# A change to a kernel

A Trainium2 kernel in raw Bass. Each change is traced through the code before it is run; then its result is given, and at the end why.

## The inputs

From the reference program:

~~~python
kernel_name = 'mk_early_fusion_embed_d1_tok_img256_r4_73974f'
~~~

The reference program's inputs, by name, type and shape:

~~~text
x: float32 [64, 64, 64, 3]
x_txt: int32 [64, 77]
L0_tok_fc0_w: float32 [3, 32]
L0_tok_fc0_b: float32 [32]
L0_tok_ln0_g: float32 [32]
L0_tok_ln0_b: float32 [32]
L0_tok_w1r: float32 [4, 32, 32, 12, 12]
L0_tok_w1i: float32 [4, 32, 32, 12, 12]
L0_tok_w2r: float32 [4, 32, 32, 12, 12]
L0_tok_w2i: float32 [4, 32, 32, 12, 12]
L0_tok_conv_w: float32 [4, 32, 32]
L0_tok_conv_b: float32 [4, 32]
L0_tok_ln_g: float32 [4, 32]
L0_tok_ln_b: float32 [4, 32]
L0_tok_fc1_w: float32 [32, 128]
L0_tok_fc1_b: float32 [128]
L0_tok_fc2_w: float32 [128, 64]
L0_tok_fc2_b: float32 [64]
L0_tok_fc3_w: float32 [64, 1]
L0_tok_fc3_b: float32 [1]
L0_txt_token_emb: float32 [8000, 64]
L0_txt_instr_emb: float32 [1024, 64]
L0_txt_arg_emb: float32 [1024, 64]
L0_txt_gamma: float32 [64]
L0_txt_beta: float32 [64]
L0_attn_W_qkv: float32 [192, 64]
L0_attn_W_proj: float32 [64, 64]
L0_attn_b_proj: float32 [64]
L0_attn_temperature: float32 [1]
L0_ffn_route_id: int32 [64]
L0_ffn_Wi: float32 [128, 64]
L0_ffn_bi: float32 [128]
L0_ffn_Wr: float32 [2, 16, 128, 128]
L0_ffn_br: float32 [2, 16, 128]
L0_ffn_Ws: float32 [2, 1, 128, 128]
L0_ffn_bs: float32 [2, 1, 128]
L0_ffn_Wo: float32 [64, 128]
L0_ffn_bo: float32 [64]
~~~

## The kernel

This version passes the check below. Parts that the changes do not touch are left out, as marked.

~~~python
import numpy as np
import concourse.bass as bass
from concourse import mybir
from contextlib import ExitStack, nullcontext
F32 = mybir.dt.float32
I32 = mybir.dt.int32
ALU = mybir.AluOpType
ACT = mybir.ActivationFunctionType
AX = mybir.AxisListType
IMGS, Y, X, C = 64, 64, 64, 32
PAIRS = IMGS // 2
KX, KYH = 12, 12
KY = 2 * KYH
MODES = KYH * KX
LAYERS = 4
CH = C // 2
STEM = 0
# ... lines 18 to 20 left out
TXT = 77
# ... lines 22 to 26 left out
def at_least(eng, sem, value):
    if isinstance(value, int) and value <= 0:
        return
    eng.wait_ge(sem, value)
def waits_apart(eng, passed):
    eng.sem_inc(passed, 1)
def couple(step, i, per, pairs=2):
# ... lines 34 to 36 left out
def each_step(eng, step, drain, per):
    couple(step, 0, per)
    couple(step, 1, per)
    with eng.Fori(2, COUPLES - 1) as i:
        couple(step, i, per)
    couple(step, COUPLES - 1, per)
    couple(step, COUPLES, per, drain)
def behind(i, p, j, lag, per):
    n, j = divmod(per * p + j - lag, per)
    i, p = i + n // 2, n % 2
    if isinstance(i, int) and not 0 <= i < COUPLES:
        return None
    return i, p, j
def token_network(nc, t, tokens):
    with ExitStack() as ctx:
        def sb(name, shape, dt=F32):
            return ctx.enter_context(nc.sbuf_tensor(name, shape, dt))
        def sem(name):
            return ctx.enter_context(nc.semaphore(name))
# ... lines 56 to 60 left out
        ho = [sb(f"ho{h}", [128, 8, 128]) for h in range(2)]
# ... lines 62 to 72 left out
        sums, root, inv, step = ([sb(f"{n}{h}", [128, 2, 16]) for h in range(2)] for n in ("sums", "root", "inv", "step"))
# ... lines 74 to 111 left out
        stem_gb = sb("stem_gb", [128, 4])
# ... lines 113 to 124 left out
        PAD = 64
        add = [a1[:, b, 0:PAD + TXT] for b in range(2)]
# ... lines 127 to 133 left out
        ps = ctx.enter_context(nc.psum_tensor("ps", [128, 8, 512], F32))
        def is_last(s):
            return isinstance(s, int) and s == LAYERS
        def main_ps(s, h, u):
            return ps[:, u if is_last(s) else 2 * h + u, :]
        def quad_ps(h):
            return ps[:, 0, 128 * h:128 * h + 128]
        def channel_ps(q):
            return ps[:, 1 + q, 0:256]
        t_mid, t_last = ps[:, 4, :], ps[:, 2, :]
        z_mid, z_last = [ps[:, 5 + c, :] for c in range(2)], [ps[:, 6 + c, 0:128] for c in range(2)]
        x_ps = ps[:, 6, 0:2 * MODES]
        a_ps = ps[:, 7, 0:8 * TRIG * 2]
        hx_ps = ps[:, 5, 0:256]
        xs_ps = ps[:, 6:8, 0:MODES]
        ax_ps, xk_ps = ps[:, 7, MODES:MODES + XCH * TRIG * 2], ps[:, 7, 512 - MODES:512]
        f1_ps, f2_ps, f3_ps = ps[:, 4:8, :], ps[:, 4:6, :], ps[:, 3, :]
# ... lines 151 to 175 left out
        t_ready = sem("t_ready")
        hc_ready = sem("hc_ready")
# ... lines 178 to 185 left out
        x_ready = sem("x_ready")
# ... lines 187 to 190 left out
        h_out = [sem(f"h_out{h}") for h in range(2)]
# ... lines 192 to 213 left out
        loads = [(wgram, t["fc0g"]), (pick, t["pick"]), (f0x, t["fc0x"]), (cb, t["conv_b"]), (cw, t["conv_w"]), (gbx, t["gbx"]), (lnp, t["lnp"]), (stem_gb, t["stem_gb"]),
# ... lines 215 to 223 left out
        def where(i, p, h, lag):
            c = behind(i, p, h, lag, 2)
            return c and (2 * c[0] + c[1], c[2])
# ... lines 227 to 254 left out
        def _(sp):
# ... lines 256 to 282 left out
            def store_h(s, g, h):
                sp.wait_ge(hc_ready, 4 * rank(s, g) + 2 * h + 2)
                waits_apart(sp, passed)
                sp.dma_start(h_half(g, h), ho[h][:].rearrange("p a n -> p (a n)")).then_inc(h_out[h], 16)
# ... lines 287 to 289 left out
            def stem_step(i, p, h):
                g = 2 * i + p
                if behind(i, p, h, 0, 2):
                    if p == 0 and h == 0:
                        load_w(0, i)
                    if h == 1 and (nxt := behind(i, p, 0, -4, 2)):
# ... lines 296 to 298 left out
                if h == 0 and not (isinstance(i, int) and g == 0) and behind(i, p, h, 0, 2) and (nxt := behind(i, p, h, -2, 2)):
# ... lines 300 to 302 left out
                if c := where(i, p, h, 3):
                    store_h(0, *c)
            each_step(sp, stem_step, 2, 2)
# ... lines 306 to 308 left out
            def between(s, final):
                for h in range(2):
                    sp.wait_ge(h_out[h], 16 * PAIRS * s)
# ... lines 312 to 322 left out
            def layer_pass(s):
                between(s, False)
                def step(i, p, h):
                    g = 2 * i + p
                    if p == 0 and h == 0 and behind(i, p, h, 0, 2):
                        load_w(s, i)
                    if nxt := where(i, p, h, -2):
# ... lines 330 to 332 left out
                    if h == 1 and behind(i, p, h, 0, 2) and (nxt := where(i, p, 0, -4)):
# ... lines 334 to 336 left out
                    if h == 0:
                        for lag in (3, 2):
                            if c := where(i, p, h, lag):
                                store_h(s, *c)
                each_step(sp, step, 2, 2)
            def last_pass(s):
                between(s, True)
                def step(i, p, h):
                    g = 2 * i + p
                    if behind(i, p, h, 0, 2) and (nxt := where(i, p, h, -4)):
# ... lines 347 to 353 left out
                    if h == 0 and (c := behind(i, p, 1, 4, 2)):
# ... lines 355 to 370 left out
                each_step(sp, step, 2, 2)
# ... lines 372 to 378 left out
        def _(pe):
            pe.wait_ge(const_in, NCONST)
            pe.wait_ge(consts_ready, CONSTS)
            def keep_awake(bank, columns, count):
                for _ in range(count):
                    if columns > 128:
                        moving = ident[:].unsqueeze(1).to_broadcast([128, columns // 128, 128])
                    else:
                        moving = ident[:, 0:columns]
                    nc.tensor.matmul(bank[:, 0:columns], ident[:], moving, start=True, stop=True)
# ... lines 389 to 434 left out
            def i1(s, g, first, end):
                if first == 0:
                    pe.wait_ge(gt_ready, rank(s, g) - PAIRS + 1)
                    pe.wait_ge(x_ready, PAIRS * s if isinstance(g, int) and g < 3 else rank(s, g) - 2)
# ... lines 439 to 452 left out
            def turn(s, b, g, h, k):
                n = 4 * rank(s, g) + 2 * h
                pe.wait_ge(hp_ready, n + 2)
                pe.wait_ge(hc_ready, n + k)
# ... lines 457 to 459 left out
                last.then_inc(t_ready, 1)
            def turn_last(g, h, k):
                n = 4 * rank(LAYERS, g) + 2 * h
                pe.wait_ge(norm_ready, n + 2)
                pe.wait_ge(hc_ready, n + k)
# ... lines 465 to 467 left out
                last.then_inc(t_ready, 1)
# ... lines 469 to 477 left out
                                                    hp[b][:, u, 8 * j + k].rearrange("p v r -> p (v r)"),
                                                    d1[:, a].rearrange("p x s -> p (x s)"),
                                                    start=True, stop=True, tile_position=(0, row))
                last.then_inc(a_psr, 1)
            def f2(s, b, g, m):
                if m == 0:
                    pe.wait_ge(a_ready, 4 * rank(s, g) + 4)
                    at_least(pe, x_ready, rank(s, g))
                for a in range(6):
                    for c in range(2):
                        o = KY * (6 * m + a)
                        last = nc.tensor.matmul(x_ps[64 * c:64 * c + 64, o:o + KY],
                                                asb[b][:, KX * m + 2 * a + c].rearrange("y c s -> y (c s)"),
                                                cy[:], start=True, stop=True, tile_position=(0, 64 * c))
                if m == 1:
                    last.then_inc(x_psr, 1)
            def turn_x(b, g, h):
                pe.wait_ge(norm_ready, 4 * g + 2 * h + 2)
                at_least(pe, hx_ready, 2 * g + h)
                for r in range(8):
                    q, a = divmod(r, 2)
                    last = nc.tensor.matmul(hx_ps[32 * q:32 * q + 16, 128 * a:128 * a + 128],
                                            hx[b].rearrange("p u k v r -> p (u k v) r")[:, :, 8 * h + r], ident[:],
                                            start=True, stop=True, tile_position=(0, 32 * q))
                last.then_inc(hx_psr, 1)
            def channels_out(g, h):
                pe.wait_ge(hx_ready, 2 * g + h + 1)
                at_least(pe, hc_ready, 4 * g + 2 * h)
                for q in range(4):
                    k = slice(32 * q, 32 * q + 32)
                    last = nc.tensor.matmul(channel_ps(q), f0x[k, 0, :], hxT[h][k], start=True, stop=True, tile_position=(32 * q, 0))
                    if q % 2:
                        last.then_inc(t_ready, 1)
            def f1_x(b, g):
                pe.wait_ge(norm_ready, 4 * g + 4)
                at_least(pe, xk_ready, g)
                for k in range(XCH):
                    for a in range(2):
                        for u in range(2):
                            row = 64 * a + 32 * u
                            last = nc.tensor.matmul(ax_ps[row:row + 32, 2 * TRIG * k:2 * TRIG * k + 2 * TRIG],
                                                    hx[b][:, u, k].rearrange("p v r -> p (v r)"),
                                                    d1[:, a].rearrange("p x s -> p (x s)"),
                                                    start=True, stop=True, tile_position=(0, row))
                last.then_inc(a_psr, 1)
            def f2_x(g):
                pe.wait_ge(a_ready, g + 1)
                at_least(pe, x_ready, g)
                for a in range(6):
                    for m in range(2):
                        for c in range(2):
                            row = 64 * m + 32 * c
                            last = nc.tensor.matmul(xk_ps[row:row + 2 * XCH, KY * a:KY * a + KY],
                                                    asx[:, KX * m + 2 * a + c].rearrange("y k s -> y (k s)"),
                                                    cy[:], start=True, stop=True, tile_position=(0, row))
                last.then_inc(xk_psr, 1)
            def modes_out(g):
                pe.wait_ge(xk_ready, g + 1)
                at_least(pe, x_ready, g)
                pe.wait_ge(a_ready, min(g + 2, PAIRS) if isinstance(g, int) else g + 2)
                for m in range(2):
                    k = slice(64 * m, 64 * m + 32 + 2 * XCH)
                    last = nc.tensor.matmul(xs_ps[:, m, :], f0x[k, 1, :], xk[k], start=True, stop=True, tile_position=(64 * m, 0))
                last.then_inc(x_psr, 1)
            def stem():
# ... lines 543 to 552 stand in the diff
                        f1_x(c[1], 2 * c[0] + c[1])
                    if c := behind(i, p, h, 2, 2):
# ... lines 555 to 563 stand in the diff
                    return nullcontext() if isinstance(g, int) else pe.If(g >= 2)
                def where_next(g):
                    return nullcontext() if isinstance(g, int) else pe.If(g < PAIRS - 1)
                def step(g):
                    edge = isinstance(g, int)
                    here = not edge or g < PAIRS
                    old, older = not edge or 1 <= g <= PAIRS, not edge or g >= 2
                    if here:
                        conv(s, 0, g, 0)
                    drain = edge and g == PAIRS
                    if older:
                        with where_older(g):
                            turn(s, 0, g - 2, 1, 1)
                            f2(s, 0, g - 2, 0)
                    if drain:
                        keep_awake(z_mid[0], 256, 1)
                    if old:
                        turn(s, 0, g - 1, 0, 0)
                    if older:
                        with where_older(g):
                            f2(s, 0, g - 2, 1)
                    if drain:
                        keep_awake(z_mid[0], 256, 1)
                    if old:
                        turn(s, 0, g - 1, 0, 1)
                    if drain:
                        keep_awake(z_mid[0], 512, 1)
                    if here:
                        widen(s, 0, g, 1)
                    if old:
                        f1(s, 0, g - 1, 0)
                    if here:
                        conv(s, 0, g, 1)
                    for j, piece in enumerate(((0, 6), (6, 11), (11, 16))):
                        if here:
                            with where_next(g):
                                i1(s, g + 1, *piece)
                        if drain:
                            keep_awake(z_mid[0], 128, 2)
                        if old and j == 2:
                            turn(s, 0, g - 1, 1, 0)
                        if old:
                            f1(s, 0, g - 1, j + 1)
                    if edge and g == 0:
                        keep_awake(ps[:, 7, :], 512, 3)
                    if edge and g == PAIRS + 1:
                        keep_awake(z_mid[0], 256, 1)
                    if not edge or g < PAIRS - 1:
                        with where_next(g):
                            widen(s, 0, g + 1, 0)
                widen(s, 0, 0, 0)
                step(0)
                with pe.Fori(1, PAIRS) as g:
                    step(g)
                step(PAIRS)
                step(PAIRS + 1)
            def mix(s):
                before = KY // 2 * (s - 1)
                pe.wait_ge(x_ready, PAIRS * s)
                pe.wait_ge(w_cent, COUPLES * s)
                pe.wait_ge(hc_ready, 4 * PAIRS * s)
                waits_apart(pe, passed)
                for e in range(KY // 2):
                    if e >= 4:
# ... lines 628 to 630 left out
                    for a in range(6):
                        for j in range(2):
                            for b in range(2):
                                k, mode = slice(64 * b, 64 * b + 64), KY * a + 2 * e + j
                                last = nc.tensor.matmul(
                                    ps[64 * j:64 * j + 64, 2 * (e % 4) + b, 64 * a:64 * a + 64],
# ... lines 637 to 641 left out
                keep_awake(ps[:, 0, :], 512, 6)
# ... lines 643 to 645 left out
            def fc1_rows(g, h, k):
                n = 4 * g + 2 * h + k
                pe.wait_ge(hc_ready, 4 * PAIRS * LAYERS + n + 1)
                at_least(pe, a2_ready, n)
                pe.wait_ge(zl_ready, batches_before(g, h, k))
                for y in range(4):
                    rows = slice(32 * y, 32 * y + 32)
                    last = nc.tensor.matmul(f1_ps[:, y, :], fc1[rows],
                                            ho[h][rows, 4 * k:4 * k + 4, :].rearrange("c a n -> c (a n)"),
# ... lines 655 to 678 left out
            def last_pass(s):
                def step(i, p, h):
                    g = 2 * i + p
                    heads, c, nxt = where(i, p, h, 2), where(i, p, h, 1), where(i, p, h, -2)
                    for k in range(2):
                        if heads:
                            fc1_rows(*heads, k)
                        if k == 0 and behind(i, p, h, 0, 2):
                            widen(s, p, g, h)
                            conv(s, p, g, h)
                        if k == 1 and (d := where(i, p, h, 3)):
# ... lines 690 to 696 left out
                each_step(pe, step, 2, 2)
# ... lines 698 to 711 left out
        def _(act):
# ... lines 713 to 721 left out
                    dst = sq[u][:, 0:C, :].rearrange("p (v c) n -> p v (c n)", v=2)
                nc.scalar.activation(dst, main_ps(s, h, u).rearrange("p (v n) -> p v n", v=2), ACT.Square
                                     ).then_inc(sq_ready, 1)
            def gelu(s, g, h, u):
                if u == 0 and h == 0:
                    act.wait_ge(a_psr, 4 * rank(s, g))
                if u == 0 and h == 1:
                    act.wait_ge(t_ready, 4 * rank(s, g))
                act.wait_ge(zt_ready, 4 * (rank(s, g) - PAIRS) + 2 * h + u + 1)
                nc.scalar.activation(hp_unit(0, h, u), zt[h][:, u].rearrange("p (n r) -> p n r", r=8), ACT.Gelu
                                     ).then_inc(hp_ready, 1)
            def hc_copy(s, g, h, k):
                if k == 0:
                    at_least(act, h_out[h], 16 * rank(s, g))
                act.wait_ge(t_ready, 4 * rank(s, g) + 2 * h + k + 1)
                dst = ho[h][:, 4 * k:4 * k + 4].rearrange("p a n -> p (a n)")
                if s is STEM:
                    src = ps[:, 1 + 2 * k:3 + 2 * k, 0:256]
                    nc.scalar.activation(dst.rearrange("p (q n) -> p q n", q=2), src, ACT.Identity, bias=stem_gb[:, 1:2], scale=stem_gb[:, 0:1]
                                         ).then_inc(hc_ready, 1)
                else:
                    nc.scalar.copy(dst, t_mid).then_inc(hc_ready, 1)
            def stem_root(g, h):
                act.wait_ge(var_ready, 4 * g + 2 * h + 2)
                nc.scalar.activation(root[h][:], sums[h][:], ACT.Sqrt).then_inc(root_ready, 1)
            def affine(g, h, k):
                act.wait_ge(t_ready, 4 * rank(LAYERS, g) + 2 * h + k + 1)
                nc.scalar.activation(ho[h][:, 4 * k:4 * k + 4].rearrange("p a n -> p (a n)"), t_last, ACT.Identity,
                                     bias=lnp[:, 1:2], scale=lnp[:, 0:1]).then_inc(hc_ready, 1)
            def a_copy(s, b, g, j):
                act.wait_ge(a_psr, 4 * rank(s, g) + j + 1)
                nc.scalar.copy(asb[b][:, :, 8 * j:8 * j + 8, :].rearrange("p x g s -> p g x s"),
                               a_ps.rearrange("p (g x s) -> p g x s", g=8, s=2)).then_inc(a_ready, 1)
            def z_copy(s, g):
                act.wait_ge(z_psr, rank(s, g) - PAIRS + 1)
                nc.scalar.copy(z_part(zb[0], CH, CH), z_mid[1][0:64 + 2 * TRIG].rearrange("k (c e n) -> k c e n", c=CH, e=2)
                               ).then_inc(zb_ready[1], 1)
            def x_copy(s, g):
                act.wait_ge(x_psr, rank(s, g) + 1)
                dst = xsb[:, :, bass.ds(2 * g, 2)]
                if s is STEM:
                    nc.scalar.activation(dst, xs_ps.rearrange("p m k -> p k m"), ACT.Copy, scale=stem_gb[:, 2:3]).then_inc(x_ready, 1)
                else:
                    nc.scalar.copy(dst, x_ps.rearrange("p (m k) -> p k m", m=2)).then_inc(x_ready, 1)
            def coefficients(s, g, n):
                if n == 0:
                    act.wait_ge(gt_in[0], 96 * (rank(s, g) - PAIRS + 1))
                dst, src = gt[0][:, :, :, n, :], gin[:, :, n].rearrange("k m a c -> k c m a")
                if n == 0:
                    nc.scalar.copy(dst, src)
                else:
                    nc.scalar.activation(dst, src, ACT.Copy, scale=side[:]).then_inc(gt_ready, 1)
            def hx_copy(g, h):
                act.wait_ge(hx_psr, 2 * g + h + 1)
                at_least(act, t_ready, 4 * g + 2 * h - 2)
                nc.scalar.copy(hxT[h], hx_ps).then_inc(hx_ready, 1)
            def ax_copy(g):
                act.wait_ge(a_psr, g + 1)
                at_least(act, xk_psr, g)
                nc.scalar.copy(asx.rearrange("p x k s -> p k x s"), ax_ps.rearrange("p (k x s) -> p k x s", k=XCH, s=2)
                               ).then_inc(a_ready, 1)
            def xk_copy(g):
                act.wait_ge(xk_psr, g + 1)
                at_least(act, x_psr, g)
                nc.scalar.copy(xk, xk_ps).then_inc(xk_ready, 1)
# ... lines 787 to 797 stand in the diff
                    if c := where(i, p, h, 2):
# ... lines 799 to 807 stand in the diff
                def even(i, p):
                    here, old, older, nxt = (where(i, p, 0, lag) for lag in (0, 2, 4, -2))
                    if here:
                        square(s, here[0], 0, 0)
                    if older:
                        hc_copy(s, older[0], 1, 1)
                    if here:
                        square(s, here[0], 0, 1)
                    if old:
                        gelu(s, old[0], 1, 0)
                        hc_copy(s, old[0], 0, 0)
                    if here and nxt:
                        coefficients(s, nxt[0], 0)
                    if old:
                        gelu(s, old[0], 1, 1)
                        hc_copy(s, old[0], 0, 1)
                    if older:
                        x_copy(s, older[0])
                    if here and nxt:
                        coefficients(s, nxt[0], 1)
                def odd(i, p):
                    here, old, nxt = (where(i, p, 0, lag) for lag in (0, 2, -2))
                    if old:
                        a_copy(s, 0, old[0], 0)
                    if here:
                        square(s, here[0], 1, 0)
                        square(s, here[0], 1, 1)
                    if old:
                        a_copy(s, 0, old[0], 1)
                        a_copy(s, 0, old[0], 2)
                    if nxt:
                        z_copy(s, nxt[0])
                    if old:
                        hc_copy(s, old[0], 1, 0)
                        a_copy(s, 0, old[0], 3)
                    if here:
                        gelu(s, here[0], 0, 0)
                        gelu(s, here[0], 0, 1)
                each_step(act, lambda i, p, h: odd(i, p) if h else even(i, p), 2, 2)
            def mix(s):
                for e in range(KY // 2):
                    stored(act, s, e)
                    act.wait_ge(mix_ready, KY // 2 * (s - 1) + e + 1)
                    nc.scalar.copy(gs[e % ROWBUFS][:, :, 1], by_group(ps[:, 2 * (e % 4) + 1, 0:KX * C])).then_inc(gs_ready[1], 1)
                    if e > 0:
                        store_rows(act, s, e - 1, 1)
                store_rows(act, s, KY // 2 - 1, 1)
                all_stored(act, s)
                load_rows(act, 0, 0, 1)
            def conv_weights(s):
                act.wait_ge(main_ready, 2 * PAIRS * s)
                nc.scalar.copy(cwl[:], cw[:, bass.ds(s - 1, 1)].rearrange("p a n -> p (a n)")).then_inc(cw_ready, 1)
            def gelu1(g, h, k):
                act.wait_ge(f1_psr, 4 * g + 2 * h + k + 1)
                for u in range(2):
                    nc.scalar.activation(a1[:, 2 * u:2 * u + 2, :], f1_ps[:, 2 * u:2 * u + 2, :], ACT.Gelu, bias=fc1b[:]
                                         ).then_inc(a1_ready, 1)
            def gelu2(g, h, k):
                act.wait_ge(f2_psr, 4 * g + 2 * h + k + 1)
                at_least(act, f3_psr, 2 * g + h - 1)
                nc.scalar.activation(a2h[h][k][:], f2_ps, ACT.Gelu, bias=fc2b[:]).then_inc(a2_ready, 1)
            def last_pass(s):
                def step(i, p, h):
                    heads, c = where(i, p, h, 2), where(i, p, h, 1)
                    for k in range(2):
                        if heads:
                            gelu1(*heads, k)
                        if k == 0 and behind(i, p, h, 0, 2):
# ... lines 876 to 881 left out
                each_step(act, step, 2, 2)
# ... lines 883 to 894 left out
            for h in range(2):
                act.wait_ge(h_out[h], 16 * PAIRS * LAYERS)
            last_pass(LAYERS)
        @block.vector
        def _(dve):
            def text_rows():
# ... lines 901 to 908 left out
                link(*[v.memset(tile, 0.0) for tile in (*add, *top)], v.memset(idx[:], 0), v.memset(tmhalf[:], -0.5))
                dve.wait_ge(txt_in, 48)
                link(v.tensor_scalar(add[0][:, PAD + 1:], state[:, 0:TXT - 1], 5.0, None, ALU.is_equal))
                link(v.tensor_tensor(top[0][:, PAD:], add[0][:, PAD:], pos, ALU.mult))
                b = 0
                for d in (1, 2, 4, 8, 16, 32, 64):
                    link(v.tensor_tensor(add[1 - b][:, PAD:], add[b][:, PAD:], add[b][:, PAD - d:PAD - d + TXT], ALU.add),
# ... lines 916 to 918 left out
                for half in range(2):
                    k, r, w = TH * half, slice(64 * half, 64 * half + 64), TH if half == 0 else TXT - TH
                    for m, src in enumerate((state[r, k:k + w], add[b][r, PAD + k:PAD + k + w], args[r, k:k + w])):
# ... lines 922 to 930 left out
            def text_sum():
                v, wide, link = nc.vector, [128, TH, 64], chained(0)
                dve.wait_ge(gathered, 16 * 3 * TH)
                for rows in (rows1, rows2):
                    link(*[v.tensor_tensor(emb[:, piece], emb[:, piece], tile, ALU.add) for piece, tile in rows])
                link(v.tensor_reduce(tstat[:], emb[:], axis=AX.X, op=ALU.add))
                link(v.tensor_scalar(tstat[:], tstat[:], 1.0 / 64, None, ALU.mult))
                link(v.tensor_tensor(emb[:], emb[:], tstat[:].unsqueeze(2).to_broadcast(wide), ALU.subtract))
            def text_squares():
                v, link = nc.vector, chained(TNORM - 8)
                link(*[v.tensor_tensor(tile, emb[:, piece], emb[:, piece], ALU.mult) for piece, tile in rows1])
                link(*[v.tensor_reduce(tstat[:, piece], tile, axis=AX.X, op=ALU.add) for piece, tile in rows1])
                link(v.tensor_scalar(tstat[:], tstat[:], 1.0 / 64, EPS, ALU.mult, ALU.add))
            def text_end(n):
                v, wide = nc.vector, [128, TH, 64]
                if n == 0:
                    dve.wait_ge(trstd_ready, 1)
                    v.tensor_tensor(emb[:], emb[:], tstat[:].unsqueeze(2).to_broadcast(wide), ALU.mult).then_inc(tnorm, 1)
                if n == 1:
                    dve.wait_ge(tnorm, TNORM - 2)
                    v.tensor_tensor(emb[:], emb[:], txt_gb[:, 0:1, :].to_broadcast(wide), ALU.mult).then_inc(tnorm, 1)
                if n == 2:
                    dve.wait_ge(tnorm, TNORM - 1)
                    v.tensor_tensor(emb[:], emb[:], txt_gb[:, 1:2, :].to_broadcast(wide), ALU.add).then_inc(tnorm, 1)
# ... lines 955 to 962 left out
            for n, (tile, mean, shape) in enumerate(small):
                nc.vector.tensor_reduce(mean, tile, axis=AX.X, op=ALU.add).then_inc(small_step, 1)
                dve.wait_ge(small_step, 2 * n + 1)
                nc.vector.tensor_scalar(mean, mean, 1.0 / C, None, ALU.mult).then_inc(small_step, 1)
# ... lines 967 to 971 left out
            nc.vector.tensor_tensor(gprod[:], wgram[:, 1:1 + XCH], wgram[:, 0:1].to_broadcast([128, XCH, C]), ALU.mult
                                    ).then_inc(small_step, 1)
            dve.wait_ge(small_step, steps + 1)
            nc.vector.tensor_reduce(gram[:], gprod[:], axis=AX.X, op=ALU.add).then_inc(small_step, 1)
            dve.wait_ge(small_step, steps + 2)
            nc.vector.tensor_tensor(gram[:], gram[:], pick[:, 32:32 + XCH], ALU.add).then_inc(small_step, 1)
            dve.wait_ge(small_step, steps + 3)
            wide = [128, 2, XCH, 16]
            nc.vector.tensor_tensor(quad[:], gram[:].unsqueeze(1).unsqueeze(3).to_broadcast(wide),
                                    pick[:, 0:32].rearrange("p (u n) -> p u n", u=2).unsqueeze(2).to_broadcast(wide), ALU.mult
# ... lines 982 to 988 left out
            nc.vector.tensor_scalar(stem_gb[:, 3:4], stem_gb[:, 3:4], float(Y * X), None, ALU.mult).then_inc(consts_ready, 1)
            for gain in (gbx[:, :, 0, :], lnp[:, 0:1], stem_gb[:, 0:1], stem_gb[:, 2:3]):
                nc.vector.tensor_scalar(gain, gain, float(np.sqrt(C)), None, ALU.mult).then_inc(consts_ready, 1)
            nc.vector.memset(ps[:, 4:8, :], 0.0).then_inc(consts_ready, 1)
            dve.wait_ge(consts_ready, CONSTS - 1)
            nc.vector.tensor_scalar(cb[:], cb[:], float(Y * X), None, ALU.mult).then_inc(consts_ready, 1)
            dve.wait_ge(consts_ready, CONSTS)
            def reduce(s, g, h, u):
# ... lines 997 to 1003 left out
                nc.vector.tensor_reduce(dst, src, axis=AX.X, op=ALU.add).then_inc(var_ready, 1)
            def normalise(s, g, h, u):
                n = 4 * rank(s, g) + 2 * h + u
                dve.wait_ge(rstd_ready, n + 1)
                if is_last(s):
                    dve.wait_ge(t_ready, 2 * (2 * rank(s, g) + h) - 2)
# ... lines 1010 to 1015 left out
                nc.vector.tensor_tensor(by_px(zt[h][:, u]), by_px(main_ps(s, h, u)), scale, ALU.mult).then_inc(norm_ready, 1)
            def by_input(tile, h):
                return tile.rearrange("p u k v r -> p u (k v) r")[:, :, :, 8 * h:8 * h + 8]
            def quad_form(i, p, h):
# ... lines 1020 to 1024 left out
                nc.vector.tensor_tensor(prod[h][:].rearrange("p u k (v r) -> p u (k v) r", v=2),
                                        quad_ps(h).rearrange("p (u k r) -> p u k r", u=2, r=8), by_input(xp[p], h), ALU.mult
                                        ).then_inc(prod_ready, 1)
                dve.wait_ge(prod_ready, q + 1)
                at_least(dve, root_ready, q - 1)
                nc.vector.tensor_reduce(sums[h][:], prod[h][:].rearrange("p u k n -> p u n k"), axis=AX.X, op=ALU.add
                                        ).then_inc(var_ready, 1)
                dve.wait_ge(var_ready, 2 * q + 1)
                nc.vector.tensor_scalar(sums[h][:], sums[h][:], C * EPS, None, ALU.max).then_inc(var_ready, 1)
            def stem_scale(g, h):
                q = 2 * g + h
                v = nc.vector
                dve.wait_ge(root_ready, q + 1)
                v.reciprocal(inv[h][:], root[h][:]).then_inc(newton, 1)
                dve.wait_ge(newton, 4 * q + 1)
                v.tensor_tensor(step[h][:], inv[h][:], inv[h][:], ALU.mult).then_inc(newton, 1)
                dve.wait_ge(newton, 4 * q + 2)
                v.scalar_tensor_tensor(step[h][:], step[h][:], -0.5, sums[h][:], ALU.mult, ALU.mult).then_inc(newton, 1)
                dve.wait_ge(newton, 4 * q + 3)
                v.scalar_tensor_tensor(inv[h][:], step[h][:], 1.5, inv[h][:], ALU.add, ALU.mult).then_inc(newton, 1)
            def stem_normalise(i, p, h):
                g = 2 * i + p
                dve.wait_ge(newton, 4 * (2 * g + h) + 4)
                if h == 0:
                    at_least(dve, a_psr, g - 1)
                    at_least(dve, hx_psr, 2 * (g - 1))
                for u in range(2):
                    part = (slice(None), u, slice(None), slice(None), slice(8 * h, 8 * h + 8))
                    nc.vector.tensor_tensor(hx[p][part], xp[p][part],
                                            inv[h][:, u].rearrange("p (v r) -> p v r", v=2).unsqueeze(1)
                                            .to_broadcast([128, XCH, 2, 8]), ALU.mult).then_inc(norm_ready, 1)
            def channels(s, which):
                return gbx[:, bass.ds(s, 1), which, :].rearrange("p a c -> p (a c)")
            def gain(s, g, h, u):
                z = zt[h][:, u].rearrange("p (c n) -> p c n", c=C)
                dve.wait_ge(norm_ready, 4 * rank(s, g) + 2 * h + u + 1)
                nc.vector.tensor_tensor(z, z, channels(s, 0).unsqueeze(2).to_broadcast([128, C, 16]), ALU.mult
                                        ).then_inc(gain_ready, 1)
            def bias(s, g, h, u):
                z = zt[h][:, u].rearrange("p (c n) -> p c n", c=C)
                dve.wait_ge(gain_ready, 4 * rank(s, g) + 2 * h + u + 1)
                nc.vector.tensor_tensor(z, z, channels(s, 1).unsqueeze(2).to_broadcast([128, C, 16]), ALU.add
                                        ).then_inc(zt_ready, 1)
            def z_copy(s, g):
                dve.wait_ge(z_psr, rank(s, g) - PAIRS + 1)
                nc.vector.tensor_copy(z_part(zb[0], 0, CH), z_mid[0][0:64 + 2 * TRIG].rearrange("k (c e n) -> k c e n", c=CH, e=2)
                                      ).then_inc(zb_ready[0], 1)
            def z_copy_last(b, g, h, e):
                dve.wait_ge(zl_psr, 4 * g + 2 * h + e + 1)
                for c in range(2):
                    nc.vector.tensor_copy(z_part_last(zb[b], CH * c + 8 * h + 4 * e, 4),
                                          z_last[c][0:64 + 2 * TRIG].rearrange("k (c n r) -> k c n r", c=4, r=8)
                                          ).then_inc(zl_ready, 1)
            def coefficients(b, g):
                dve.wait_ge(gt_in[b], 48 * (g - b) + 96 + 96 * (LAYERS - 1) * PAIRS * (1 - b))
                for n in range(2):
                    dst, src = gt[b][:, :, :, n, :], gin[:, :, n].rearrange("k m a c -> k c m a")
                    if n == 0:
                        nc.vector.tensor_copy(dst, src)
                    else:
                        nc.vector.tensor_scalar(dst, src, side[:], None, ALU.mult).then_inc(gt_ready, 1)
            def w_sum(s, i):
                dve.wait_ge(w_in, 16 * (COUPLES * s + i + 1))
                if not (isinstance(i, int) and i == 0 and s is STEM):
# ... lines 1089 to 1100 stand in the diff
                        stem_normalise(*old)
                    if p == 0 and h == 1 and here:
                        w_sum(STEM, i)
                for i in range(2):
                    couple(step, i, 2)
                text_rows()
                with dve.Fori(2, COUPLES) as i:
                    couple(step, i, 2)
                couple(step, COUPLES, 2, 3)
            def layer(s):
                def even(i, p):
                    here, old = where(i, p, 0, 0), where(i, p, 0, 1)
                    if old:
                        normalise(s, *old, 0)
                        gain(s, *old, 0)
                        bias(s, *old, 0)
                    if here:
                        reduce(s, *here, 0)
                    if old:
                        normalise(s, *old, 1)
                        gain(s, *old, 1)
                        bias(s, *old, 1)
                    if here:
                        reduce(s, *here, 1)
                def odd(i, p):
                    here, old = where(i, p, 1, 0), where(i, p, 1, 1)
                    if old:
                        normalise(s, *old, 0)
                        gain(s, *old, 0)
                        bias(s, *old, 0)
                    if here:
                        reduce(s, *here, 0)
                    if old:
                        normalise(s, *old, 1)
                    if here:
                        reduce(s, *here, 1)
                    if old:
                        gain(s, *old, 1)
                    if nxt := where(i, p, 0, -2):
                        z_copy(s, nxt[0])
                    if old:
                        bias(s, *old, 1)
                    if here and p == 0:
                        w_sum(s, i)
                each_step(dve, lambda i, p, h: odd(i, p) if h else even(i, p), 2, 2)
            def last_pass(s):
                def step(i, p, h):
                    c, nxt = where(i, p, h, 1), where(i, p, h, -2)
                    if c:
                        normalise(s, *c, 0)
                        normalise(s, *c, 1)
                    if behind(i, p, h, 0, 2):
                        reduce(s, 2 * i + p, h, 0)
                    if nxt:
                        z_copy_last(1 - p, *nxt, 0)
                    if behind(i, p, h, 0, 2):
                        reduce(s, 2 * i + p, h, 1)
                    if h == 1 and (soon := where(i, p, 0, -4)):
                        coefficients(p, soon[0])
                    if d := where(i, p, h, 3):
                        out_copy(*d, 1 - p if h else p)
                    if nxt:
                        z_copy_last(1 - p, *nxt, 1)
                    if isinstance(i, int) and i == 1 and p == 0:
# ... lines 1165 to 1167 left out
                each_step(dve, step, 2, 2)
            def out_copy(g, h, b):
# ... lines 1170 to 1172 left out
                nc.vector.tensor_scalar(hst[b][:, 512 * h:512 * h + 512], f3_ps, fc3b[:], None, ALU.add).then_inc(hst_ready, 1)
            def mix(s):
                for e in range(KY // 2):
                    stored(dve, s, e)
                    dve.wait_ge(mix_ready, KY // 2 * (s - 1) + e + 1)
                    copy = nc.vector.tensor_copy(gs[e % ROWBUFS][:, :, 0], by_group(ps[:, 2 * (e % 4), 0:KX * C]))
                    if e == 0:
# ... lines 1180 to 1182 left out
                        copy = nc.vector.tensor_tensor(dc, dc, cb[:, bass.ds(s - 1, 1), :]
                                                       .rearrange("p a (g c) -> p (a g) c", g=2), ALU.add)
                    copy.then_inc(gs_ready[0], 1)
            stem()
            dve.wait_ge(x_ready, PAIRS)
            nc.vector.tensor_scalar(xsb[:, 0, :], xsb[:, 0, :], stem_gb[:, 3:4], None, ALU.add).then_inc(dc_ready, 1)
# ... lines 1189 to 1204 left out
        def _(pool):
# ... lines 1206 to 1211 left out
            def w_centre(s, i):
                k = COUPLES * s + i
                chunk = wsb[:, bass.ds(i * WCH, WCH)]
                if s is STEM and isinstance(i, int) and i == 0:
# ... lines 1216 to 1218 left out
                nc.gpsimd.tensor_scalar(wmean[:], wmean[:], 1.0 / C, None, ALU.mult).then_inc(w_sub, 1)
# ... lines 1220 to 1224 left out
                nc.gpsimd.tensor_tensor(chunk[:, :, 0, :], chunk[:, :, 0, :], sgn[:].unsqueeze(2).to_broadcast([128, WCH, C]),
                                        ALU.mult).then_inc(w_cent, 1)
            def run_pass(s, final=False):
                def step(i, p, h):
                    if behind(i, p, h, 0, 2):
# ... lines 1230 to 1233 left out
                each_step(pool, step, 0, 2)
            def stem():
                paced = 4 * (COUPLES - 2)
                for i in range(COUPLES):
                    for j in range(4):
                        if j == 1:
                            w_centre(STEM, i)
# ... lines 1241 to 1270 left out
def attention_and_experts(nc, t, tokens, out):
    with ExitStack() as ctx:
        def sb(name, shape, dt=F32):
            return ctx.enter_context(nc.sbuf_tensor(name, shape, dt))
        def sem(name):
            return ctx.enter_context(nc.semaphore(name))
# ... lines 1277 to 1323 left out
        ps = ctx.enter_context(nc.psum_tensor("pst", [128, 8, 512], F32))
        s_ps = ps[:, 0:2, 0:4 * KEYS]
        p_ps = ps[0:KEYS, 2:4, :]
        o_ps = ps[:, 4, 0:3 * HEADS * (HD + 1)]
        fr_ps = [ps[:, 5, :], ps[:, 6, :]]
        ff_ps = ps[:, 7, :]
# ... lines 1330 to 1381 left out
        def at(i, p, b, lag):
            return behind(i, p, b, lag, 3)
# ... lines 1384 to 1386 left out
        def _(sp):
# ... lines 1388 to 1415 left out
            each_step(sp, step, 3, 3)
# ... lines 1417 to 1419 left out
        def _(pe):
# ... lines 1421 to 1554 left out
            each_step(pe, step, 2, 3)
        @block.scalar
        def _(act):
# ... lines 1558 to 1630 left out
            each_step(act, step, 2, 3)
        @block.vector
        def _(dve):
# ... lines 1634 to 1645 left out
            nc.vector.tensor_scalar(hmask[:], hmask[:], temp[:], None, ALU.mult).then_inc(t_setup, 1)
            def norm(x, n, sq, st, mu, va, chain, base, va_ready, g, free):
                wide = [128, 3, 64]
                nc.vector.tensor_reduce(st[:], x[:], axis=AX.X, op=ALU.add).then_inc(chain, 1)
                dve.wait_ge(chain, base + 4 * g + 1)
                nc.vector.tensor_scalar(mu[:], st[:], 1.0 / 64, None, ALU.mult).then_inc(chain, 1)
# ... lines 1652 to 1655 left out
                nc.vector.tensor_tensor(sq[:], n[:], n[:], ALU.mult).then_inc(chain, 1)
                dve.wait_ge(chain, base + 4 * g + 4)
                nc.vector.tensor_reduce(va[:], sq[:], axis=AX.X, op=ALU.add).then_inc(va_ready, 1)
            def norm_end(n, rs, rs_ready, n_ready, g):
                dve.wait_ge(rs_ready, 2 * g + 2)
                nc.vector.tensor_tensor(n[:], n[:], rs[:].unsqueeze(2).to_broadcast([128, 3, 64]), ALU.mult).then_inc(n_ready, 1)
# ... lines 1662 to 1668 left out
            def with_mask(i, p, b):
# ... lines 1670 to 1673 left out
                nc.vector.tensor_tensor(tile[:].rearrange("p (a h) k -> p a h k", a=2),
                                        s_ps.rearrange("p a (h k) -> p a h k", h=4),
                                        mask[:, b, :].unsqueeze(1).unsqueeze(1).to_broadcast([128, 2, 4, KEYS]),
                                        ALU.add).then_inc(sm_ready, 1)
# ... lines 1678 to 1683 left out
            def o_norm(i, p):
# ... lines 1685 to 1690 left out
                nc.vector.tensor_tensor(osb[:].rearrange("p b (h d) -> p (b h) d", h=HEADS),
                                        sums[:, :, 0:HD], rden[:].unsqueeze(2).to_broadcast([128, 3 * HEADS, HD]),
                                        ALU.mult).then_inc(osb_ready, 1)
            def residual(i, p):
# ... lines 1695 to 1698 left out
                nc.vector.tensor_tensor(h1[p][:], fr_ps[0][:, 0:192].rearrange("p (b d) -> p b d", b=3), xr[p][:], ALU.add
# ... lines 1700 to 1703 left out
            def weights(i, p):
                g = num(i, p)
                at_least(dve, y_psr, g - 1)
                for m in range(2):
                    e = dve.value_load(route[0:1, bass.ds(4 * i + 2 * p + m, 1)], min_val=0, max_val=EXPERTS - 1)
                    last = nc.vector.tensor_tensor(wc[p][:, :, m, :], wr[:, :, bass.ds(e, 1), :].rearrange("p l a n -> p l (a n)"),
                                                   ws[:], ALU.add)
                last.then_inc(wc_ready, 1)
            def final(i, p):
# ... lines 1713 to 1716 left out
                nc.vector.tensor_tensor(fin[p][:], ff_ps[:, 0:192].rearrange("p (b d) -> p b d", b=3), h1b[p][:], ALU.add
# ... lines 1718 to 1722 left out
            nc.vector.tensor_tensor(ws[:, :, 0:HID], ws[:, :, 0:HID], ident[:].unsqueeze(1).to_broadcast([128, 2, HID]), ALU.add
# ... lines 1724 to 1746 left out
            each_step(dve, step, 3, 3)
        @block.gpsimd
        def _(pool):
            pool.wait_ge(t_setup, 6)
            def power(va, rs, va_ready, rs_ready, i, p):
# ... lines 1752 to 1754 left out
                nc.gpsimd.tensor_scalar(va[:], va[:], 1.0 / 64, EPS, ALU.mult, ALU.add).then_inc(rs_ready, 1)
                pool.wait_ge(rs_ready, 2 * g + 1)
                nc.gpsimd.tensor_tensor(rs[:], va[:], mh[:], ALU.pow).then_inc(rs_ready, 1)
            def keys(i, p, m):
# ... lines 1759 to 1763 left out
                nc.gpsimd.tensor_tensor(km[p][:, m], kT[:, m:m + 1, :].to_broadcast(wide), hmask[:].unsqueeze(2).to_broadcast(wide),
                                        ALU.mult).then_inc(km_ready, 1)
# ... lines 1766 to 1770 left out
            def with_bias(i, p):
# ... lines 1772 to 1774 left out
                nc.gpsimd.tensor_tensor(h1b[p][:], h1[p][:], bo[:].unsqueeze(1).to_broadcast([128, 3, 64]), ALU.add
# ... lines 1776 to 1794 left out
            each_step(pool, step, 2, 3)
def layouts(inp):
# ... lines 1797 to 1840 left out
    out["stem_gb"] = np.stack([np.tile(np.repeat(sg, 2), 2), np.tile(np.repeat(sb_, 2), 2), np.tile(np.repeat(sg, 2), 2),
# ... lines 1842 to 1860 left out
    for b_ in range(3):
# ... lines 1862 to 1864 left out
        for m in range(2):
            mask[64 * m:64 * m + BLK, b_] = np.where(far, -1e30, 0)
    out["mask"] = mask
    head = np.where(np.arange(64)[:, None] // HD == np.arange(HEADS), HD ** -0.5, 0)
# ... lines 1869 to 1886 left out
    weight = np.where(kx == 0, 1.0, 2.0)[:, None] / (64 * 64)
# ... lines 1888 to 1915 left out
~~~

## The check

Each version is built for the chip and then run in the instruction-level simulator with its race detector on. The run must end, and the outputs must be finite and agree with the reference within bounds. A version can fail by a data race, a semaphore race, a deadlock, NaN or inf, wrong values, a read of memory that it has not written, or a refusal by the build. The simulator fills memory that was never written with NaN and refuses most reads of bytes that still belong to an earlier tile.

## Change 1, to the kernel above

~~~diff
--- before.py
+++ after.py
@@ -543,10 +543,12 @@
                 def step(i, p, h):
                     if behind(i, p, h, 0, 2):
                         widen_stem(p, i, h)
-                    if p == 1 and h == 1 and behind(i, p, h, 0, 2):
-                        at_least(pe, x_ready, 2 * i - 1)
+                    if h == 0 and (c := where(i, p, h, 5)):
+                        modes_out(c[0])
+                    if h == 1 and (c := where(i, p, h, 3)):
+                        at_least(pe, x_ready, c[0])
                         waits_apart(pe, passed)
-                        keep_awake(xs_ps[:, 0, :], 112, 3)
+                        keep_awake(ps[:, 6, :], 256, 1)
                     if c := where(i, p, h, 3):
                         channels_out(*c)
                     if h == 1 and (c := behind(i, p, h, 2, 2)):
@@ -555,9 +557,7 @@
                         turn_x(c[1], 2 * c[0] + c[1], h)
                     if h == 0 and (c := where(i, p, h, 3)):
                         f2_x(c[0])
-                    if h == 1 and (c := where(i, p, h, 4)):
-                        modes_out(c[0])
-                each_step(pe, step, 2, 2)
+                each_step(pe, step, 3, 2)
                 pe.sem_inc(a_psr, 3 * PAIRS)
             def layer(s):
                 def where_older(g):
@@ -787,11 +787,13 @@
             def stem():
                 def step(i, p, h):
                     g, out = 2 * i + p, where(i, p, h, 3)
+                    if h == 0 and (c := where(i, p, h, 5)):
+                        x_copy(STEM, c[0])
                     if out:
                         hc_copy(STEM, *out, 0)
                     if behind(i, p, h, 0, 2):
                         stem_root(g, h)
-                    if out:
+                    if out and h == 0:
                         hc_copy(STEM, *out, 1)
                     if h == 1 and (c := where(i, p, h, 2)):
                         ax_copy(c[0])
@@ -799,9 +801,7 @@
                         hx_copy(*c)
                     if h == 0 and (c := where(i, p, h, 3)):
                         xk_copy(c[0])
-                    if h == 1 and (c := where(i, p, h, 4)):
-                        x_copy(STEM, c[0])
-                each_step(act, step, 2, 2)
+                each_step(act, step, 3, 2)
                 act.sem_inc(a_ready, 3 * PAIRS)
                 act.sem_inc(sq_ready, 4 * PAIRS)
             def layer(s):
@@ -1089,12 +1089,19 @@
                     dve.wait_ge(w_cent, COUPLES * s + i)
                 nc.vector.tensor_reduce(wmean[:], wsb[:, bass.ds(i * WCH, WCH)],
                                         axis=AX.X, op=ALU.add).then_inc(w_mean, 1)
+            def hc_half(g, h):
+                at_least(dve, h_out[h], 16 * g)
+                dve.wait_ge(t_ready, 4 * g + 2 * h + 2)
+                nc.vector.tensor_scalar(ho[h][:, 4:8, :].rearrange("p (q a) n -> p q (a n)", q=2), ps[:, 3:5, 0:256],
+                                        stem_gb[:, 0:1], stem_gb[:, 1:2], ALU.mult, ALU.add).then_inc(hc_ready, 1)
             def stem():
                 def step(i, p, h):
                     old = behind(i, p, h, 1, 2)
                     here = behind(i, p, h, 0, 2)
                     if here:
                         quad_form(i, p, h)
+                    if h == 1 and (c := where(i, p, h, 3)):
+                        hc_half(*c)
                     if old:
                         o = 2 * old[0] + old[1]
                         stem_scale(o, old[2])
~~~

### Trace

1. The hunks in order.
 - PE `step`: `modes_out` moves from `h == 1`, lag 4, at the end of the step to `h == 0`, lag 5, near its start. It touches banks 6 and 7 (`xs_ps`), `x_psr`, `xk_ready`, `x_ready`, `a_ready`.
 - PE `step`: the keep-awake moves from once per couple, with wait `x_ready >= 2*i - 1`, to every `h == 1` step with wait `x_ready >= c[0]`, `c = where(i, p, h, 3)`. It writes bank 6, columns 0:256.
 - PE and ACT stem: the drain argument of `each_step` goes from 2 to 3.
 - ACT `step`: `x_copy` moves from `h == 1`, lag 4, to `h == 0`, lag 5, at the front. The second `hc_copy` runs only when `h == 0`.
 - DVE: new `hc_half` reads banks 3 and 4, writes `ho[h][:, 4:8]`, waits on `h_out[h]` and `t_ready`, and increments `hc_ready`. It is called at `h == 1`, lag 3.

2. Which halves do the new calls name? `behind` takes `divmod(per * p + j - lag, per)`, so half-step number 2g+h is reduced by the lag. At `h == 1`, lag 3 gives 2g-2, which is pair g-1, half 0. At `h == 0`, lag 3 gives 2g-3, which is pair g-2, half 1. ACT therefore keeps k=1 for half 1, and DVE takes k=1 for half 0. The split is complementary: each pair still gets four increments of `hc_ready`, three from ACT and one from DVE. A first reading that both engines serve half 1 would be wrong.

3. Can `hc_ready` be met by the wrong increments, now that two engines raise it? For pair g the contributions are ACT (g,0,0), DVE (g,0,1), ACT (g,1,0), ACT (g,1,1). ACT waits `t_ready >= 4g+1`, DVE waits `4g+2`. Those come from `channels_out(g, 0)`, which has `at_least(pe, hc_ready, 4 * g + 2 * h)`, so nothing of pair g is added before the count is 4g. The next `channels_out(g, 1)` needs 4g+2, which both ACT and DVE must have supplied. `store_h` waits for `4g+2h+2`, also an even boundary. No printed stem wait asks for 4g+1. Closed by the `at_least` line in `channels_out`.

4. Is the new DVE instruction legal? Destination: `ho[0][:, 4:8, :]` as `p q (a n)` is [128, 2, 256]; source: `ps[:, 3:5, 0:256]` is [128, 2, 256]. There is one tensor input from PSUM, SBUF output, and two fp32 `[P, 1]` scalars of one dtype. Mult by `stem_gb[:, 0:1]` then add of `stem_gb[:, 1:2]` equals ACT's Identity with scale and bias. The scaled gain is complete because DVE executes `dve.wait_ge(consts_ready, CONSTS)` first.

5. Do banks or `ho` collide? For half 0, ACT reads banks 1 and 2 while DVE reads 3 and 4. In the stem PE writes these four only in `channels_out`, whose next trip waits for both copies through `hc_ready`. The Trainium skill's PSUM page makes bank × quadrant the unit of collision, and these are different banks. ACT writes `ho[0][:, 0:4]` and DVE writes `ho[0][:, 4:8]`. Before rewriting, DVE has `at_least(dve, h_out[h], 16 * g)`: for g=1 that is 16, the completed store of pair 0. Closed.

6. PE's moved `modes_out`, by hand. At `h == 0`, lag 5:
 - g=2 (i=1, p=0): divmod(-5, 2) = (-3, 1), i = 1 + (-2) = -1, so None.
 - g=3 (i=1, p=1): divmod(-3, 2) = (-2, 1), i = 0, p = 0, so `modes_out(0)`.
 - In general step g issues `modes_out(g-3)`. 
 Two of its own waits: `xk_ready >= g-2` is served by `f2_x(g-3)` of the previous step and ACT's `xk_copy`; `a_ready >= g-1` needs `ax_copy(g-2)`, which ACT issues at `h == 1`, lag 2 of step g-1. Both lie earlier. With drain 3, the last g is expected to reach the last pair; the body of `couple` is left out, so its exact tail is not traced.

7. `f2_x` at `h == 0`, lag 3, names pair g-2 and waits `x_ready >= g-2`, meaning copies of pairs 0..g-3. `modes_out(g-3)` was issued earlier in the same PE step, and ACT's `x_copy(g-3)` stands first in its step. Closed: count g-2 is reachable.

8. Is the new keep-awake's wait reachable too? The lines:
 `if h == 1 and (c := where(i, p, h, 3)): at_least(pe, x_ready, c[0])`.
 At `h == 1` step 2 gives pair g-1, not pair g-2, so the wait is `x_ready >= g-1`: copies of pairs 0..g-2.
 - g=0: None.
 - g=1: i=0, p=1: divmod(0, 2) = (0, 0), so i=0, p=0, c = (0, 0). Value 0, `at_least` returns.
 - g=2: i=1, p=0: divmod(-2, 2) = (-1, 0), i = 1 + (-1) = 0, p = 1, c = (1, 0). The wait is `x_ready >= 1`.
 By then PE has issued `modes_out` of no pair at all, since `modes_out(0)` comes at g=3, `h == 0`.

9. Can anything else raise `x_ready` to 1? In the stem it is raised by ACT's `x_copy(STEM, 0)`, which first waits `x_psr >= 1`. `x_psr` is raised in `modes_out` and, in layers, `f2` with `m == 1`. Both are PE instructions, and both stand behind the stuck wait in PE's program. A hidden early increment would contradict `at_least(pe, x_ready, g)` in `f2_x` and `modes_out` as guards, and `dve.wait_ge(x_ready, PAIRS)` as the end of 32 stem copies. So PE waits for ACT's copy, the copy waits for `modes_out(0)`, and `modes_out(0)` is behind the wait.

10. Was the old form different? At p=1, h=1 it waited `2*i - 1 = g-2`, while `modes_out` had been issued through pair g-3 (lag 4 at `h == 1` names g-2, after the wait). The count g-2 was reachable. A middle trip of the new form, g=10, asks for 9 where only 8 pairs (0..7) have been issued. The gap is one on every trip, so the loop never escapes it.

11. Does anything fail before that point? The keep-awake at g=1 writes bank 6 with no reader yet. PE has waited for `consts_ready >= CONSTS`, which covers the memset of banks 4 to 7. `channels_out(0, 0)` follows it, and the copies of step 3 are ordered. ACT reaches `x_copy(0)` at g=3 and stops on `x_psr`; DVE then runs out of PE results.

12. Weighing: the DVE half-copy and the shared `hc_ready` are sound. The wait before the new keep-awake is one pair too high, and it blocks PE at g=2, `h == 1` on every schedule. No race is met before it. The forecast is a hang.

Verdict before the run: it deadlocks (chance of passing: 3 in 100).

### Result

The version deadlocked.

~~~text
DeadlockException: Deadlock detected!
simulate(): machine quiescent with 12 timeline(s) still parked — deadlock:
  Core 0: ACT waits for PE, PE waits for ACT.
  The program has branches, so an instruction said to be still to come may never run.
  Core 0: ACT is stuck at I-5692 (Activation, kernel.py:740): t_ready (Sem126) is 4 and must be >= 5. PE I-1316 (Matmult, kernel.py:508) would add 1, but comes 4 instructions after I-1311, where PE is stuck; 68 more instructions would add to it.
  Core 0: PE is stuck at I-1311 (EventSemaphore, just before kernel.py:388): x_ready (Sem137) is 0 and must be >= 1. ACT I-5702 (Activation, kernel.py:763) would add 1, but comes 6 instructions after I-5692, where ACT is stuck; 15 more instructions would add to it.
  Core 0: SP is stuck at I-113 (EventSemaphore, just before kernel.py:286): hc_ready (Sem127) is 4 and must be >= 6. DVE I-7586 (Tensor
~~~

## Trying a fix

Steps 8 and 9 found it. I-1311 is the keep-awake's wait: at g=2 `c[0]` is 1, so PE needs `x_ready` 1 from ACT's I-5702. ACT waits at I-5692 for `t_ready` 5. `c[0] - 1` counts the copies of issued pairs. The SP line's end is cut.

~~~diff
--- before.py
+++ after.py
@@ -547,5 +547,5 @@
                         modes_out(c[0])
                     if h == 1 and (c := where(i, p, h, 3)):
-                        at_least(pe, x_ready, c[0])
+                        at_least(pe, x_ready, c[0] - 1)
                         waits_apart(pe, passed)
                         keep_awake(ps[:, 6, :], 256, 1)
~~~

At step g the wait becomes `x_ready >= g-2`. It covers the copy of pair g-3, the last that `modes_out` wrote to bank 6, and `f2_x(g-2)` already needed that count at `h == 0`. So it is reachable and still protects the reader. The value -1 at g=1 returns at once. The risk left is what the hang hid: the drain of 3, whose `couple` body is left out, and `hc_ready` raised by two engines. Both look sound. Chance of passing: 86 in 100.

The patched version passed the check.

The run confirms that `c[0] - 1` can be met and that the larger drain and the shared `hc_ready` pass in the simulator; the patched version was not run on a chip. The patch cures the fault and gives up no part of the change. It adds no order either: `f2_x(g-2)` has already waited for the same `x_ready` count in that step. No hunk was tested alone.

## Why change 1 failed

The deciding rule comes from the code: a wait cannot be met by work that depends on an instruction behind that wait on its own queue. Before the change, `2 * i - 1` equalled g-2, and `modes_out` had been issued through pair g-3, so the awaited copies were always within reach.

A chip would hang too (not run). The Trainium skill's hang-debugging page lists unsatisfiable semaphore waits as a cause.

The trace in hindsight. Step 8 decided it, with steps 9 and 10 showing that the copy depends on work behind the wait and that the old count was g-2.

Step 11 is false where it says "ACT reaches `x_copy(0)` at g=3 and stops on `x_psr`". ACT stops earlier, in its g=2, `h == 1` step, at the `hc_copy` of pair 1, half 0, which waits for `t_ready`.

Step 5's claim that in the stem PE writes banks 1 to 4 only in `channels_out` rested partly on left-out lines such as `widen_stem`, and step 6 left the drain tail untraced. The patched version keeps both and passed in the simulator.

To carry over. When a software-pipelined step moves a producer to another lag or half-step, or rewrites a wait on its result, work out the pair each lag names at that `h`. Compare the awaited count with what the same queue has already issued, at the first trip whose wait is not skipped, at a middle trip and in the drain.
